# A change to a kernel

A Trainium2 kernel in Tile for eight cores. Each change is traced through the code before it is run; then its result is given, and at the end why.

## The inputs

From the reference program:

~~~python
kernel_name = 'mk_xattn_seq_d1_seqx_r4_2646a0'
~~~

The reference program's inputs, by name, type and shape, before any split over the cores:

~~~text
x: bfloat16 [2, 1024, 256]
ctx_1024: bfloat16 [2, 77, 256]
L0_xattn_sa_wq: bfloat16 [256, 256]
L0_xattn_sa_bq: bfloat16 [256]
L0_xattn_sa_wk: bfloat16 [256, 256]
L0_xattn_sa_bk: bfloat16 [256]
L0_xattn_sa_wv: bfloat16 [256, 256]
L0_xattn_sa_bv: bfloat16 [256]
L0_xattn_sa_wo: bfloat16 [256, 256]
L0_xattn_sa_bo: bfloat16 [256]
L0_xattn_ca_wq: bfloat16 [256, 256]
L0_xattn_ca_bq: bfloat16 [256]
L0_xattn_ca_wk: bfloat16 [256, 256]
L0_xattn_ca_bk: bfloat16 [256]
L0_xattn_ca_wv: bfloat16 [256, 256]
L0_xattn_ca_bv: bfloat16 [256]
L0_xattn_ca_wo: bfloat16 [256, 256]
L0_xattn_ca_bo: bfloat16 [256]
L0_xattn_ln1_g: bfloat16 [256]
L0_xattn_ln1_b: bfloat16 [256]
L0_xattn_ln2_g: bfloat16 [256]
L0_xattn_ln2_b: bfloat16 [256]
L0_xattn_ln3_g: bfloat16 [256]
L0_xattn_ln3_b: bfloat16 [256]
L0_xattn_router_w: bfloat16 [256, 8]
L0_xattn_router_b: bfloat16 [8]
L0_xattn_e_w1: bfloat16 [8, 256, 1024]
L0_xattn_e_b1: bfloat16 [8, 1024]
L0_xattn_e_w2: bfloat16 [8, 1024, 256]
L0_xattn_e_b2: bfloat16 [8, 256]
~~~

## The kernel

This version passes the check below.

~~~python
import numpy as np
import ml_dtypes
import concourse.bass as bass
import concourse.tile as tile
from concourse import mybir
BF = mybir.dt.bfloat16
F32 = mybir.dt.float32
U32 = mybir.dt.uint32
AF = mybir.ActivationFunctionType
ALU = mybir.AluOpType
D, H, HD, FF, E = 256, 16, 16, 1024, 8
SK = 77
CAP = 64
NEG = -1.0e30
def input_shard_spec():
    return {
        "x": ("core_a", None, None),
        "ctx_1024": ("core_a", None, None),
    }
def _tables():
    p = np.arange(128)
    cols = {}
    cols["i32"] = (p[:, None] == np.arange(32)[None, :]).astype(np.float32)
    cols["tri"] = (p[:, None] < p[None, :]).astype(np.float32) + 128.0 * np.eye(128)
    cols["iota"] = np.tile(128 + np.arange(CAP)[None, :], (128, 1))
    ind = np.zeros((128, 8, CAP))
    for f in range(8):
        ind[f, f, :] = 1.0
    cols["ind"] = ind.reshape(128, 8 * CAP)
    cols["mask8"] = np.where(p[:, None] // 16 == np.arange(8)[None, :], 0.25, 0.0)
    off, parts, o = {}, [], 0
    for k, v in cols.items():
        off[k] = (o, o + v.shape[1])
        o += v.shape[1]
        parts.append(v)
    tab = np.concatenate(parts, axis=1).astype(ml_dtypes.bfloat16)
    k = np.arange(128)
    msk = np.stack(
        [
            np.where((p[:, None] < 32) & (k[None, :] > 4 * p[:, None] + r), NEG, 0.0)
            for r in range(4)
        ]
    ).astype(ml_dtypes.bfloat16)
    return tab, off, msk, np.eye(128).astype(ml_dtypes.bfloat16)
def kernel(tc, ins, outs):
    nc = tc.nc
    I = {k.replace("L0_xattn_", ""): v[tuple(slice(None) for _ in v.shape)] for k, v in ins.items()}
    out = outs[0][:, :, :]
    tab_np, off, msk_np, id_np = _tables()
    tab_d = nc.inline_tensor(tab_np, name="ctab")
    msk_d = nc.inline_tensor(msk_np, name="cmask")
    id_d = nc.inline_tensor(id_np, name="cident")
    ET = mybir.EngineType
    psS_cm = tc.psum_pool(name="psS", bufs=4)
    with (
        tc.sbuf_pool(name="sb", bufs=1) as sb,
        tc.psum_pool(name="psC", bufs=1) as psC,
        tc.manual_schedule(engines={ET.Pool, ET.SP}),
    ):
        psS = psS_cm.__enter__()
        st, F, W, R = {}, {}, {}, {}
        def S(shape, dt=BF, name=None, bufs=None):
            return sb.tile(shape, dt, name=name, tag=name, bufs=bufs)
        def pbig(dt=F32, shape=(128, 512)):
            return psS.tile(list(shape), dt, name="big", tag="big")
        def pcb(dt=F32, shape=(128, 512)):
            return psC.tile(list(shape), dt, name="cb", tag="cb", bufs=2)
        def psm(shape, dt=F32, t=0):
            if t == 0:
                return psC.tile(shape, dt, name="sm", tag="sm")
            return st["psE"].tile(shape, dt, name="smb", tag="smb")
        x = I["x"][0]
        x_sb = S([128, 8, D], name="x_sb")
        xv = x.rearrange("(j p) d -> p j d", p=128)
        identt = S([128, 128], name="ident")
        ident = identt[:]
        nc.sync.dma_start(out=x_sb[:, 0:4, :], in_=xv[:, 0:4, :])
        nc.scalar.dma_start(out=identt[:], in_=id_d[:, :])
        def loadw(eng, name):
            t = S([128, 2, D], name=name)
            eng.dma_start(out=t[:], in_=I[name].rearrange("(k p) n -> p k n", p=128))
            W[name] = t
        cols = S([128, 16], name="cols")
        CN = ["sa_bq", "sa_bk", "ca_bq", "ca_bk", "ln1_g", "ln1_b", "ln2_g", "ln2_b"]
        def loadcol(eng, name):
            i = CN.index(name)
            with nc.allow_non_contiguous_dma(reason="small bias columns"):
                eng.dma_start(out=cols[:, 2 * i : 2 * i + 2], in_=I[name].rearrange("(k p) -> p k", p=128))
        def loadrow(eng, name, n=D):
            t = S([128, n], name=name + "_r")
            eng.dma_start(out=t[:], in_=I[name].unsqueeze(0).broadcast_to([128, n]))
            R[name] = t
        loadw(nc.scalar, "sa_wq")
        loadw(nc.sync, "sa_wk")
        loadcol(nc.gpsimd, "sa_bq")
        loadcol(nc.gpsimd, "sa_bk")
        tab = S([128, tab_np.shape[1]], name="tab")
        def T(k):
            return tab[:, off[k][0] : off[k][1]]
        zer = S([128, 512], name="zer")
        nc.vector.memset(zer[:], 0.0)
        dum = S([128, 1], F32, name="dum")
        nc.scalar.activation(dum[:], zer[:, 0:1], AF.Exp)
        nc.sync.dma_start(out=tab[:], in_=tab_d[:, :])
        r_act = nc.scalar.partition_id() % 4
        r_pe = nc.tensor.partition_id() % 4
        mskt = S([128, 128], name="mskt")
        nc.scalar.dma_start(out=mskt[:], in_=msk_d[bass.ds(r_act, 1)][0])
        nc.sync.dma_start(out=x_sb[:, 4:8, :], in_=xv[:, 4:8, :])
        loadw(nc.sync, "sa_wv")
        loadrow(nc.gpsimd, "sa_bv")
        xq = S([128, 2, D], name="xq")
        xqv = x.rearrange("(t p r) d -> r p t d", r=4, t=2)
        nc.scalar.dma_start(out=xq[:], in_=xqv[bass.ds(r_act, 1)][0])
        loadw(nc.sync, "sa_wo")
        ctx_sb = S([SK, D], name="ctx_sb")
        nc.sync.dma_start(out=ctx_sb[:], in_=I["ctx_1024"][0])
        for n in ["ca_wk", "ca_wv", "ca_wq", "ca_wo"]:
            loadw(nc.sync, n)
        V = S([128, 8, H, 17], name="V")
        V2 = S([SK, H, 17], name="V2")
        mhalf = S([128, 1], F32, name="mhalf")
        nc.gpsimd.memset(mhalf[:], -0.5)
        nc.gpsimd.memset(V[:, :, :, 16:17], 1.0)
        nc.gpsimd.memset(V2[:, :, 16:17], 1.0)
        loadrow(nc.gpsimd, "sa_bo")
        for n in ["ca_bk", "ca_bq", "ln1_g", "ln1_b", "ln2_g", "ln2_b"]:
            loadcol(nc.gpsimd, n)
        for n in ["ca_bv", "ln1_g", "ln1_b", "ca_bo", "ln2_g", "ln2_b", "ln3_g", "ln3_b"]:
            loadrow(nc.gpsimd, n)
        rw = S([128, 2, E], name="rw")
        nc.sync.dma_start(out=rw[:], in_=I["router_w"].rearrange("(k p) n -> p k n", p=128))
        loadrow(nc.sync, "router_b", E)
        b1t = S([128, E, 128], name="b1t")
        nc.vector.memset(b1t[:], 0.0)
        nc.sync.dma_start(out=b1t[0:8, :, :], in_=I["e_b1"].rearrange("e (f p) -> f e p", p=128))
        b1s = S([64, 128], name="b1s")
        nc.sync.dma_start(out=b1s[:], in_=I["e_b1"].rearrange("e (f p) -> (e f) p", p=128))
        w1, w2 = [], []
        for c in range(4):
            a = S([128, 2, 2, FF], name=f"w1_{c}")
            nc.sync.dma_start(out=a[:], in_=I["e_w1"][2 * c : 2 * c + 2].rearrange("e (k p) f -> p e k f", p=128))
            w1.append(a)
        b2t = S([128, 4, D], name="b2t")
        b2v = I["e_b2"].rearrange("(c h) d -> h c d", h=2)
        for hh in range(2):
            nc.sync.dma_start(out=b2t[64 * hh : 64 * hh + 64], in_=b2v[hh].unsqueeze(0).broadcast_to([64, 4, D]))
        for c in range(4):
            b = S([128, 2, 8, D], name=f"w2_{c}")
            nc.sync.dma_start(out=b[:], in_=I["e_w2"][2 * c : 2 * c + 2].rearrange("e (f p) d -> p e f d", p=128))
            w2.append(b)
        Pd = {}
        for d, nh in ((1, 4), (2, 8), (3, 16)):
            for h0 in range(0, H, nh):
                P = S([128, nh, 128], name=f"P{d}_{h0}")
                nc.vector.memset(P[:, :, 0 : 32 * d], 0.0)
                Pd[d, h0] = P
        colf = S([128, 16], F32, name="colf")
        mask8 = S([128, 8], F32, name="mask8")
        def C(name, k):
            i = 2 * CN.index(name) + k
            return colf[:, i : i + 1]
        wu = pbig()
        for i in range(6):
            nc.tensor.matmul(wu[:], zer[:, 0:128], zer[:], start=True, stop=True)
        xT = S([128, 2, 1024], name="xT")
        KT = S([128, 2, 1024], name="KT")
        QZ = S([128, 2, 2, 8, 128], name="QZ")
        Qs = S([128, 2, 2, 128], name="Qs")
        def x_transpose(hh):
            for k in range(2):
                ps = pcb(BF)
                for j in range(4):
                    nc.tensor.transpose(ps[:, j * 128 : (j + 1) * 128], x_sb[:, 4 * hh + j, k * 128 : (k + 1) * 128], ident)
                sl = slice(hh * 512, hh * 512 + 512)
                if k == 0:
                    nc.vector.tensor_copy(xT[:, k, sl], ps[:])
                else:
                    nc.scalar.copy(xT[:, k, sl], ps[:])
        def key_mm(hh, m):
            sl = slice(hh * 512, hh * 512 + 512)
            pk = pcb()
            for k in range(2):
                nc.tensor.matmul(pk[:], W["sa_wk"][:, k, m * 128 : (m + 1) * 128], xT[:, k, sl], start=(k == 0), stop=(k == 1))
            if hh == 0:
                nc.scalar.activation(KT[:, m, sl], pk[:], AF.Identity, bias=C("sa_bk", m))
            else:
                nc.vector.tensor_scalar(KT[:, m, sl], pk[:], C("sa_bk", m), None, ALU.add)
        def query_mm(t):
            ps = psm([128, 2, 128])
            for m in range(2):
                for k in range(2):
                    xTr = xT[:, k, t * 512 : (t + 1) * 512].rearrange("p (q r) -> p r q", r=4)[:, bass.ds(r_pe, 1), :]
                    nc.tensor.matmul(ps[:, m : m + 1, :], W["sa_wq"][:, k, m * 128 : (m + 1) * 128], xTr, start=(k == 0), stop=(k == 1))
            return ps
        def query_ev(t, m, ps):
            nc.vector.tensor_scalar(Qs[:, m, t, :], ps[:, m, :], C("sa_bq", m), None, ALU.add)
        def query_mask(t, m, eng):
            if eng is nc.gpsimd:
                for a in range(8):
                    eng.tensor_scalar(QZ[:, m, t, a, :], Qs[:, m, t, :], mask8[:, a : a + 1], 1.0, ALU.mult, ALU.mult)
            else:
                for h in range(2):
                    eng.tensor_tensor(QZ[:, m, t, 4 * h : 4 * h + 4], Qs[:, m, t, :].unsqueeze(1).broadcast_to([128, 4, 128]), T("mask8")[:, 4 * h : 4 * h + 4].unsqueeze(2).broadcast_to([128, 4, 128]), ALU.mult)
        def values(kb2):
            ps = pcb()
            for u in range(2):
                kb = kb2 * 2 + u
                for k in range(2):
                    nc.tensor.matmul(ps[:, 256 * u : 256 * u + 256], xT[:, k, kb * 128 : (kb + 1) * 128], W["sa_wv"][:, k, :], start=(k == 0), stop=(k == 1))
            bvb = R["sa_bv"][:].rearrange("p (h e) -> p h e", h=H)
            for u in range(2):
                nc.vector.tensor_tensor(V[:, kb2 * 2 + u, :, 0:16], ps[:, 256 * u : 256 * u + 256].rearrange("p (h e) -> p h e", h=H), bvb, ALU.add)
        def attn(t):
            nkb = 4 * t + 4
            offd = [(kb, 128, h0, 4) for h0 in range(0, H, 4) for kb in range(4 * t)]
            diag = [(4 * t, 128, h0, 4) for h0 in range(0, H, 4)]
            diag1 = [(4 * t + 1, 96, h0, 4) for h0 in range(0, H, 4)]
            if t == 0:
                units = diag[0:2] + diag1[0:2] + diag[2:4] + diag1[2:4]
            else:
                units = offd + diag + diag1
            units += [(4 * t + 2, 64, h0, 8) for h0 in (0, 8)] + [(4 * t + 3, 32, 0, 16)]
            def scores(u):
                kb, n, h0, nh = u
                dg = kb >= 4 * t
                Sp = pbig()
                i32 = T("i32").unsqueeze(1)
                o = Sp[:, 0 : nh * n].rearrange("p (a q) -> p a q", a=nh)
                for m in range(h0 // 8, (h0 + nh - 1) // 8 + 1):
                    a0 = max(h0, 8 * m)
                    a1 = min(h0 + nh, 8 * m + 8)
                    om = o[:, a0 - h0 : a1 - h0]
                    nc.tensor.matmul(om, KT[:, m, kb * 128 : (kb + 1) * 128], QZ[:, m, t, a0 - 8 * m : a1 - 8 * m, 128 - n :], start=True, stop=not dg)
                    if dg:
                        nc.tensor.matmul(om[:, :, 0:32], mskt[:], i32.broadcast_to([128, a1 - a0, 32]), start=False, stop=True)
                P = S([128, 4, 128], name="Pf", bufs=14) if n == 128 else Pd[(128 - n) // 32, h0]
                nc.scalar.activation(P[:, :, 128 - n :], o, AF.Exp)
                return P
            def pv(u, P):
                kb, n, h0, nh = u
                for a in range(nh):
                    nc.tensor.matmul(acc[:, h0 + a, :], P[:, a, :], V[:, kb, h0 + a, :], start=False, stop=(kb == nkb - 1), skip_group_check=True)
            def cost(u):
                return (u[1] * u[3] + 61) / 1200.0 + 0.01
            lag = 5 if t == 0 else 2
            N = len(units)
            Ps = [scores(u) for u in units[0:3]]
            yield 0.3
            done = 0
            i = 0
            while done < N:
                if i + 3 < N and i - done < 10:
                    Ps.append(scores(units[i + 3]))
                    if i + 4 == N:
                        st["sdone", t] = True
                    i += 1
                    adv = True
                elif i + 3 >= N and i < N:
                    i += 1
                    adv = True
                else:
                    adv = False
                if t == 0 or "accfree" in st:
                    if i >= lag and done == 0:
                        acc = psS.tile([128, H, 17], F32, name="acc", tag="acc", bufs=1)
                        st["acc", t] = acc
                        nc.tensor.matmul(acc[:], zer[:, 0:128], zer[:, 0:272].rearrange("p (h e) -> p h e", h=H), start=True, stop=False, skip_group_check=True)
                    for _ in range(2):
                        if i - done > lag or (i == N and done < N):
                            pv(units[done], Ps[done])
                            done += 1
                yield cost(units[i - 1]) if adv else 0.35
        def norm_proj(t, acc, wo, res, nm):
            rs = S([128, H], F32, name="rs" + nm)
            nc.vector.reciprocal(rs[:], acc[:, :, 16])
            on = S([128, H, HD], name="on" + nm)
            for k in range(2):
                hs = slice(8 * k, 8 * k + 8)
                nc.vector.tensor_tensor(on[:, hs, :], acc[:, hs, 0:16], rs[:, hs].unsqueeze(2).broadcast_to([128, 8, HD]), ALU.mult)
            if nm == "a0":
                st["accfree"] = True
            yield 0.9
            while "xr" not in st:
                yield 0.2
            ps = psm([128, 2, 128], BF, t=t)
            onf = on[:].rearrange("p h e -> p (h e)")
            for k in range(2):
                nc.tensor.transpose(ps[:, k, :], onf[:, k * 128 : (k + 1) * 128], ident)
            oT = S([128, 2, 128], name="oT" + nm)
            nc.vector.tensor_copy(oT[:], ps[:])
            yield 0.7
            pw = psm([128, D], t=t)
            nc.tensor.matmul(pw[:], ident, res, start=True, stop=False)
            for k in range(2):
                nc.tensor.matmul(pw[:], oT[:, k, :], wo[:, k, :], start=False, stop=(k == 1))
            st["pw"] = pw
        def ln_stats(y, nm):
            s6 = S([128, 6], F32, name="st" + nm)
            nc.vector.bn_stats(s6[:], y)
            mv = S([128, 2], F32, name="mv" + nm)
            nc.vector.bn_aggr(mv[:], s6[:])
            rstd = S([128, 1], F32, name="rstd" + nm)
            ve = S([128, 1], F32, name="ve" + nm)
            nc.vector.tensor_scalar(ve[:], mv[:, 1:2], 1e-5, None, ALU.add)
            nc.gpsimd.tensor_tensor(rstd[:], ve[:], mhalf[:], ALU.pow)
            return mv, rstd
        def ln_z(t, y, nm):
            mv, rstd = ln_stats(y[:], nm)
            z = S([128, D], name="z" + nm)
            for k in range(2):
                ks = slice(k * 128, k * 128 + 128)
                nc.vector.tensor_scalar(z[:, ks], y[:, ks], mv[:, 0:1], rstd[:], ALU.subtract, ALU.mult)
            yield 2.9
            ps = psm([128, 2, 128], BF, t=t)
            for k in range(2):
                nc.tensor.transpose(ps[:, k, :], z[:, k * 128 : (k + 1) * 128], ident)
            zT = S([128, 2, 128], name="zT" + nm)
            nc.vector.tensor_copy(zT[:], ps[:])
            st["z"] = (z, zT)
        def affine(z, g, b, nm):
            xg = S([128, D], F32, name="xg" + nm)
            nc.gpsimd.tensor_tensor(xg[:], z[:], R[g][:], ALU.mult)
            xn = S([128, D], name="xn" + nm)
            nc.gpsimd.tensor_tensor(xn[:], xg[:], b, ALU.add)
            return xn
        def cross(t, zT):
            nm = f"c{t}"
            q2 = S([128, 2, 128], name="q2" + nm)
            ps = psm([128, 2, 128], t=t)
            for m in range(2):
                for k in range(2):
                    nc.tensor.matmul(ps[:, m, :], F["wq"][:, k, m * 128 : (m + 1) * 128], zT[:, k, :], start=(k == 0), stop=(k == 1))
            for m in range(2):
                nc.vector.tensor_scalar(q2[:, m, :], ps[:, m, :], F["bq"][:, m : m + 1], None, ALU.add)
            yield 1.0
            P2 = S([SK, 16, 128], name=f"P2{t}")
            for g in range(4):
                Sp = pcb()
                for a in range(4):
                    nc.tensor.matmul(Sp[0:SK, a * 128 : (a + 1) * 128], K2[:, g // 2, 4 * (g % 2) + a, :], q2[:, g // 2, :], start=True, stop=True)
                st["lastexp"] = nc.scalar.activation(P2[:, 4 * g : 4 * g + 4, :].rearrange("p a q -> p (a q)"), Sp[0:SK], AF.Exp)
                yield 0.55 if g < 3 else 0.9
            acc = psm([128, H, 17], t=t)
            for m in range(2):
                for a in range(8):
                    nc.tensor.matmul(acc[:, m * 8 + a, :], P2[:, m * 8 + a, :], V2[:, m * 8 + a, :], start=True, stop=True)
            st["acc2"] = acc
        def route(t, z, zT, x2):
            nm = f"r{t}"
            ps = psm([128, E], t=t)
            for k in range(2):
                nc.tensor.matmul(ps[:], zT[:, k, :], F["rw"][:, k, :], start=(k == 0), stop=(k == 1))
            lg = S([128, E], F32, name="lg" + nm)
            nc.vector.tensor_tensor(lg[:], ps[:], F["rb"][:], ALU.add)
            mx = S([128, E], F32, name="mx" + nm)
            nc.vector.max(mx[:], lg[:])
            M = S([128, E], name="M" + nm)
            nc.vector.tensor_scalar(M[:], lg[:], mx[:, 1:2], None, ALU.is_ge)
            yield 0.9
            pp = psm([128, E], t=t)
            nc.tensor.matmul(pp[:], T("tri"), M[:], start=True, stop=True)
            Sel = S([128, E, CAP], name="Sel" + nm)
            for h in range(2):
                es = slice(4 * h, 4 * h + 4)
                nc.vector.tensor_tensor(Sel[:, es], T("iota").unsqueeze(1).broadcast_to([128, 4, CAP]), pp[:, es].unsqueeze(2).broadcast_to([128, 4, CAP]), ALU.is_equal)
            Xg = S([128, 2, E, CAP], name="Xg" + nm)
            st["Xg", t] = Xg
            yield 0.7
            pb = [pcb(), pcb()]
            for h in range(2):
                es = slice(4 * h, 4 * h + 4)
                cs = slice(256 * h, 256 * h + 256)
                for k in range(2):
                    nc.tensor.matmul(pb[k][:, cs], z[:, k * 128 : (k + 1) * 128], Sel[:, es].rearrange("p e s -> p (e s)"), start=True, stop=True)
                nc.vector.tensor_scalar(Xg[:, 0, es].rearrange("p e s -> p (e s)"), pb[0][:, cs], C("ln2_g", 0), C("ln2_b", 0), ALU.mult, ALU.add)
                nc.scalar.activation(Xg[:, 1, es].rearrange("p e s -> p (e s)"), pb[1][:, cs], AF.Identity, bias=C("ln2_b", 1), scale=C("ln2_g", 1))
            st["routed", t] = True
            yield 0.6
            dm = S([128, E], F32, name="dm" + nm)
            nc.vector.tensor_scalar(dm[:], mx[:], mx[:, 0:1], None, ALU.subtract)
            th = S([128, E], F32, name="th" + nm)
            nc.scalar.activation(th[:], dm[:], AF.Tanh, scale=0.5)
            yield 0.4
            num = S([128, E], F32, name="num" + nm)
            nc.vector.tensor_scalar(num[:], th[:], 1.0, None, ALU.add)
            den = S([128, E], F32, name="den" + nm)
            nc.vector.tensor_scalar(den[:], th[:], -1.0, 1.0, ALU.mult, ALU.add)
            rd = S([128, E], F32, name="rd" + nm)
            nc.vector.reciprocal(rd[:], den[:])
            ex = S([128, E], F32, name="ex" + nm)
            nc.vector.tensor_tensor(ex[:], num[:], rd[:], ALU.mult)
            yield 0.4
            sm = S([128, 1], F32, name="sm" + nm)
            nc.vector.reduce_sum(sm[:], ex[:], axis=mybir.AxisListType.X)
            rsm = S([128, 1], F32, name="rsm" + nm)
            nc.vector.reciprocal(rsm[:], sm[:])
            yield 0.3
            dd = S([128, 1], F32, name="dd" + nm)
            nc.vector.tensor_scalar(dd[:], ex[:, 1:2], ex[:, 0:1], rsm[:], ALU.subtract, ALU.mult)
            tt = S([128, 1], F32, name="tt" + nm)
            nc.scalar.activation(tt[:], dd[:], AF.Tanh, scale=-0.5)
            yield 0.5
            w2nd = S([128, 1], F32, name="wts" + nm)
            nc.vector.tensor_scalar(w2nd[:], tt[:], -0.5, 0.5, ALU.mult, ALU.add)
            f1 = S([128, E], F32, name="f1" + nm)
            nc.vector.tensor_scalar(f1[:], lg[:], mx[:, 0:1], tt[:], ALU.is_ge, ALU.mult)
            f2 = S([128, E], F32, name="f2" + nm)
            nc.vector.scalar_tensor_tensor(f2[:], M[:], w2nd[:], f1[:], ALU.mult, ALU.add)
            SW = S([128, E, CAP], name="SW" + nm)
            nc.gpsimd.tensor_tensor(SW[:], Sel[:], f2[:].unsqueeze(2).broadcast_to([128, E, CAP]), ALU.mult)
            yield 2.2
            pt = psm([128, 4, 128], BF, t=t)
            swf = SW[:].rearrange("p e s -> p (e s)")
            for c in range(4):
                nc.tensor.transpose(pt[:, c, :], swf[:, c * 128 : (c + 1) * 128], ident)
            SWT = S([128, 4, 128], name="SWT" + nm)
            nc.vector.tensor_copy(SWT[:], pt[:])
            st["SWT", t] = SWT
        def chain(t):
            yield from norm_proj(t, st["acc", t], W["sa_wo"], xr[:, t, :], f"a{t}")
            yield from ln_z(t, st["pw"], f"l1{t}")
            z1, z1T = st["z"]
            while "crossready" not in st:
                yield 0.2
            xr2 = affine(z1, "ln1_g", F["lb"][:], f"l1{t}")
            yield 0.4
            yield from cross(t, z1T)
            st["crossed", t] = True
            yield 0.5
            yield from norm_proj(t, st["acc2"], W["ca_wo"], xr2[:], f"b{t}")
            yield from ln_z(t, st["pw"], f"l2{t}")
            z2, z2T = st["z"]
            x2 = affine(z2, "ln2_g", R["ln2_b"][:], f"l2{t}")
            st["x2", t] = x2
            yield 0.4
            yield from route(t, z2, z2T, x2)
        def moe(t):
            nm = f"m{t}"
            hT = {}
            def up(e):
                c, u = divmod(e, 2)
                if u == 0:
                    hT[c] = S([128, 2, 8, CAP], name=f"hT_{c}")
                ph = psE.tile([128, 8, CAP], F32, name="ph", tag="ph", bufs=3)
                pe_bias = t == 0 or e < 3
                if pe_bias:
                    nc.tensor.matmul(ph[:].rearrange("p f s -> p (f s)"), b1t[:, e, :], T("ind"), start=True, stop=False, skip_group_check=True)
                for f in range(8):
                    for k in range(2):
                        nc.tensor.matmul(ph[:, f, :], w1[c][:, u, k, f * 128 : (f + 1) * 128], Xg[:, k, e, :], start=(k == 0 and not pe_bias), stop=(k == 1), skip_group_check=pe_bias)
                if pe_bias:
                    g = nc.scalar.activation(hT[c][:, u], ph[:], AF.Gelu)
                    if t == 0 and e == 0:
                        tc.add_manual_dep(g.ins, st["lastexp"].ins.name, mybir.DependencyInfo(mybir.DependencyClass.NoSync, mybir.DependencyReason.DATA), reason="one table switch")
                    return
                hb = S([128, 8, CAP], F32, name="hb", bufs=3)
                nc.vector.tensor_tensor(hb[:], ph[:], F["b1"][:, e * 8 : e * 8 + 8].unsqueeze(2).broadcast_to([128, 8, CAP]), ALU.add)
                nc.scalar.activation(hT[c][:, u], hb[:], AF.Gelu)
            def down(c):
                pe = psE.tile([128, D], F32, name="pe", tag="pe", bufs=1)
                for f in range(8):
                    for u in range(2):
                        nc.tensor.matmul(pe[64 * u : 64 * u + 64, :], hT[c][:, u, f, :], w2[c][:, u, f, :], start=(f == 0), stop=(f == 7), skip_group_check=True)
                eo = S([128, D], name=f"eo_{c}")
                nc.vector.tensor_tensor(eo[:], pe[:], b2t[:, c, :], ALU.add)
                return eo
            def scatter(c, eo):
                nc.tensor.matmul(st["py", t][:], st["SWT", t][:, c, :], eo[:], start=False, stop=(c == 3), skip_group_check=True)
            Xg = st["Xg", t]
            dt = 0.62
            for e in range(4):
                up(e)
                yield dt
            py = psm([128, D])
            st["py", t] = py
            nc.tensor.matmul(py[:], ident, st["x2", t][:], start=True, stop=False, skip_group_check=True)
            prev = None
            for c in range(4):
                eo = down(c)
                yield 1.2
                for e in (2 * c + 4, 2 * c + 5):
                    if e < 8:
                        up(e)
                        yield dt
                if prev is not None:
                    scatter(*prev)
                prev = (c, eo)
            yield 0.3
            scatter(*prev)
            mv, rstd = ln_stats(py[:], nm)
            t1 = S([128, D], F32, name="t1" + nm)
            nc.vector.scalar_tensor_tensor(t1[:], py[:], mv[:, 0:1], R["ln3_g"][:], ALU.subtract, ALU.mult)
            yo = S([128, D], name="yo" + nm)
            nc.vector.scalar_tensor_tensor(yo[:], t1[:], rstd[:], R["ln3_b"][:], ALU.mult, ALU.add)
            st["yo", t] = yo
        def gather(t):
            yo = st["yo", t]
            ev = S([128, 8, D], name=f"every{t}")
            with tc.collective(replica_groups=[list(range(8))], shared_outs=[ev[:]], sems=1) as cc:
                (recv,) = cc.sems
                cc.remote_dma_broadcast_einops(ev[:], yo[:], remote_sem=recv, repeat="R p f -> S p R f")
                cc.wait_inc(recv, 16, acquire=[ev[:]])
            ov = out.rearrange("b (t p r) d -> t p b (r d)", t=2, r=4)[t]
            nc.sync.dma_start(out=ov, in_=ev[:].rearrange("p (b r) d -> p b (r d)", b=2))
        xr = S([128, 2, D], name="xr")
        ctxT = S([128, 2, SK], name="ctxT")
        K2s = S([128, 2, SK], name="K2s")
        K2 = S([128, 2, 8, SK], name="K2")
        def second_half():
            pq = query_mm(1)
            query_ev(1, 0, pq)
            query_mask(1, 0, nc.vector)
            query_ev(1, 1, pq)
            query_mask(1, 1, nc.gpsimd)
            yield 1.6
            values(0)
            yield 0.8
            values(1)
            yield 1.0
            nc.vector.tensor_copy(colf[:, 4:16], cols[:, 4:16])
            F["wq"] = S([128, 2, D], name="wqf")
            F["rw"] = S([128, 2, E], name="rwf")
            F["bq"] = S([128, 2], F32, name="bqf")
            F["rb"] = S([128, E], F32, name="rbf")
            for k in range(2):
                nc.vector.tensor_scalar(F["wq"][:, k, :], W["ca_wq"][:, k, :], C("ln1_g", k), None, ALU.mult)
                nc.vector.tensor_scalar(F["rw"][:, k, :], rw[:, k, :], C("ln2_g", k), None, ALU.mult)
            for t in range(2):
                nc.gpsimd.tensor_tensor(xr[:, t, :], xq[:, t, :], R["sa_bo"][:], ALU.add)
            st["xr"] = True
            F["lb"] = S([128, D], F32, name="lb")
            ps = pcb(BF, (128, 2, 512))
            for k in range(2):
                nc.tensor.transpose(ps[:, k, 0:SK], ctx_sb[:, k * 128 : (k + 1) * 128], ident[0:SK, 0:SK])
            nc.vector.tensor_copy(ctxT[:], ps[:, :, 0:SK])
            yield 0.8
            ps = pcb()
            for m in range(2):
                for k in range(2):
                    nc.tensor.matmul(ps[:, m * 256 : m * 256 + SK], W["ca_wk"][:, k, m * 128 : (m + 1) * 128], ctxT[:, k, :], start=(k == 0), stop=(k == 1))
            for m in range(2):
                nc.vector.tensor_scalar(K2s[:, m, :], ps[:, m * 256 : m * 256 + SK], C("ca_bk", m), None, ALU.add)
            for m in range(2):
                nc.vector.tensor_tensor(K2[:, m], K2s[:, m, :].unsqueeze(1).broadcast_to([128, 8, SK]), T("mask8").unsqueeze(2).broadcast_to([128, 8, SK]), ALU.mult)
            nc.gpsimd.tensor_tensor(F["lb"][:], R["ln1_b"][:], R["ca_bo"][:], ALU.add)
            yield 0.8
            ps = pcb()
            for k in range(2):
                nc.tensor.matmul(ps[0:SK, 0:D], ctxT[:, k, :], W["ca_wv"][:, k, :], start=(k == 0), stop=(k == 1))
            nc.vector.tensor_tensor(V2[:, :, 0:16], ps[0:SK, 0:D].rearrange("p (h e) -> p h e", h=H), R["ca_bv"][0:SK, :].rearrange("p (h e) -> p h e", h=H), ALU.add)
            yield 0.8
            ps = pcb()
            cb_ = 2 * CN.index("ln1_b")
            for m in range(2):
                for k in range(2):
                    nc.tensor.matmul(ps[:, m : m + 1], W["ca_wq"][:, k, m * 128 : (m + 1) * 128], cols[:, cb_ + k : cb_ + k + 1], start=(k == 0), stop=(k == 1))
            nc.vector.tensor_tensor(F["bq"][:], ps[:, 0:2], colf[:, 4:6], ALU.add)
            cb_ = 2 * CN.index("ln2_b")
            for k in range(2):
                nc.tensor.matmul(ps[:, 256 : 256 + E], cols[:, cb_ + k : cb_ + k + 1].broadcast_to([128, 128]), rw[:, k, :], start=(k == 0), stop=(k == 1))
            nc.vector.tensor_tensor(F["rb"][:], ps[:, 256 : 256 + E], R["router_b"][:], ALU.add)
            yield 0.8
            ps = pcb(BF, (128, 2, 512))
            nc.tensor.transpose(ps[:, 0, 0:64], b1s[:], ident[0:64, 0:64])
            F["b1"] = S([128, 64], F32, name="b1c")
            nc.vector.tensor_copy(F["b1"][:], ps[:, 0, 0:64])
            st["crossready"] = True
            yield 0.8
            key_mm(1, 0)
            yield 0.8
            key_mm(1, 1)
            yield 0.9
            values(2)
            yield 0.9
            values(3)
            yield 0.9
        def run(streams, until=None):
            while streams and not (until and until()):
                s = min(streams, key=lambda v: v[0])
                try:
                    s[0] += next(s[1])
                except StopIteration:
                    streams.remove(s)
                    st["end", id(s[1])] = s[0]
                    st["now"] = s[0]
            return streams
        x_transpose(0)
        nc.vector.tensor_copy(colf[:, 0:4], cols[:, 0:4])
        pq = query_mm(0)
        query_ev(0, 0, pq)
        query_mask(0, 0, nc.vector)
        query_ev(0, 1, pq)
        query_mask(0, 1, nc.vector)
        nc.vector.tensor_copy(mask8[:], T("mask8"))
        for m in range(2):
            key_mm(0, m)
        x_transpose(1)
        a0 = attn(0)
        sh = [0.5, second_half()]
        ss = [[0.0, a0], sh]
        run(ss, lambda: ("sdone", 0) in st)
        a1 = attn(1)
        ss.append([ss[0][0] + 0.3, a1])
        run(ss, lambda: not any(v[1] is a0 for v in ss))
        c0 = [st["now"], chain(0)]
        ss.append(c0)
        run(ss, lambda: not any(v[1] is a1 for v in ss))
        now = st["now"]
        psS_cm.__exit__(None, None, None)
        with tc.psum_pool(name="psE", bufs=1, reuse_waits="tile") as psE:
            st["psE"] = psE
            ss.append([now, chain(1)])
            run(ss)
            for t in range(2):
                run([[0.0, moe(t)]])
                gather(t)
~~~

## The check

Each version is built for the chip and then run in the instruction-level simulator with its race detector on. The run must end, and the outputs must be finite and agree with the reference within bounds. A version can fail by a data race, a semaphore race, a deadlock, NaN or inf, wrong values, a read of memory that it has not written, or a refusal by the build. The simulator fills memory that was never written with NaN and refuses most reads of bytes that still belong to an earlier tile. Tile gives a tile its slot at its first write; tiles of one tag take their slots in the order in which the code first writes them, while other ready work may be reordered; a deadlock over slots is found when the kernel is built.

## Change 1, to the kernel above

~~~diff
--- before.py
+++ after.py
@@ -10,6 +10,7 @@
 ALU = mybir.AluOpType
 D, H, HD, FF, E = 256, 16, 16, 1024, 8
 SK = 77
+RS_LO, RS_HI = 1.0e-25, 1.0e25
 CAP = 64
 NEG = -1.0e30
 def input_shard_spec():
@@ -41,15 +42,18 @@
             for r in range(4)
         ]
     ).astype(ml_dtypes.bfloat16)
-    return tab, off, msk, np.eye(128).astype(ml_dtypes.bfloat16)
+    j = np.arange(512)
+    mrow = np.stack([np.where(j[None, :] > 4 * p[:, None] + r, NEG, 0.0) for r in range(4)]).astype(ml_dtypes.bfloat16)
+    return tab, off, msk, np.eye(128).astype(ml_dtypes.bfloat16), mrow
 def kernel(tc, ins, outs):
     nc = tc.nc
     I = {k.replace("L0_xattn_", ""): v[tuple(slice(None) for _ in v.shape)] for k, v in ins.items()}
     out = outs[0][:, :, :]
-    tab_np, off, msk_np, id_np = _tables()
+    tab_np, off, msk_np, id_np, mrow_np = _tables()
     tab_d = nc.inline_tensor(tab_np, name="ctab")
     msk_d = nc.inline_tensor(msk_np, name="cmask")
     id_d = nc.inline_tensor(id_np, name="cident")
+    mrow_d = nc.inline_tensor(mrow_np, name="cmrow")
     ET = mybir.EngineType
     psS_cm = tc.psum_pool(name="psS", bufs=4)
     with (
@@ -120,6 +124,8 @@
         V = S([128, 8, H, 17], name="V")
         V2 = S([SK, H, 17], name="V2")
         mhalf = S([128, 1], F32, name="mhalf")
+        onec = S([128, 1], F32, name="onec")
+        nc.gpsimd.memset(onec[:], 1.0)
         nc.gpsimd.memset(mhalf[:], -0.5)
         nc.gpsimd.memset(V[:, :, :, 16:17], 1.0)
         nc.gpsimd.memset(V2[:, :, 16:17], 1.0)
@@ -274,6 +280,7 @@
         def norm_proj(t, acc, wo, res, nm):
             rs = S([128, H], F32, name="rs" + nm)
             nc.vector.reciprocal(rs[:], acc[:, :, 16])
+            st["rs" + nm] = rs
             on = S([128, H, HD], name="on" + nm)
             for k in range(2):
                 hs = slice(8 * k, 8 * k + 8)
@@ -334,7 +341,7 @@
             for m in range(2):
                 nc.vector.tensor_scalar(q2[:, m, :], ps[:, m, :], F["bq"][:, m : m + 1], None, ALU.add)
             yield 1.0
-            P2 = S([SK, 16, 128], name=f"P2{t}")
+            P2 = S([SK, 16, 128], name="P2c")
             for g in range(4):
                 Sp = pcb()
                 for a in range(4):
@@ -346,6 +353,32 @@
                 for a in range(8):
                     nc.tensor.matmul(acc[:, m * 8 + a, :], P2[:, m * 8 + a, :], V2[:, m * 8 + a, :], start=True, stop=True)
             st["acc2"] = acc
+        def combine(mx, nm):
+            dm = S([128, E], F32, name="dm" + nm)
+            nc.vector.tensor_scalar(dm[:], mx[:], mx[:, 0:1], None, ALU.subtract)
+            th = S([128, E], F32, name="th" + nm)
+            nc.scalar.activation(th[:], dm[:], AF.Tanh, scale=0.5)
+            yield 0.4
+            num = S([128, E], F32, name="num" + nm)
+            nc.vector.tensor_scalar(num[:], th[:], 1.0, None, ALU.add)
+            den = S([128, E], F32, name="den" + nm)
+            nc.vector.tensor_scalar(den[:], th[:], -1.0, 1.0, ALU.mult, ALU.add)
+            rd = S([128, E], F32, name="rd" + nm)
+            nc.vector.reciprocal(rd[:], den[:])
+            ex = S([128, E], F32, name="ex" + nm)
+            nc.vector.tensor_tensor(ex[:], num[:], rd[:], ALU.mult)
+            yield 0.4
+            sm = S([128, 1], F32, name="sm" + nm)
+            nc.vector.reduce_sum(sm[:], ex[:], axis=mybir.AxisListType.X)
+            rsm = S([128, 1], F32, name="rsm" + nm)
+            nc.vector.reciprocal(rsm[:], sm[:])
+            yield 0.3
+            dd = S([128, 1], F32, name="dd" + nm)
+            nc.vector.tensor_scalar(dd[:], ex[:, 1:2], ex[:, 0:1], rsm[:], ALU.subtract, ALU.mult)
+            tt = S([128, 1], F32, name="tt" + nm)
+            nc.scalar.activation(tt[:], dd[:], AF.Tanh, scale=-0.5)
+            yield 0.5
+            st["tt"] = tt
         def route(t, z, zT, x2):
             nm = f"r{t}"
             ps = psm([128, E], t=t)
@@ -377,30 +410,8 @@
                 nc.scalar.activation(Xg[:, 1, es].rearrange("p e s -> p (e s)"), pb[1][:, cs], AF.Identity, bias=C("ln2_b", 1), scale=C("ln2_g", 1))
             st["routed", t] = True
             yield 0.6
-            dm = S([128, E], F32, name="dm" + nm)
-            nc.vector.tensor_scalar(dm[:], mx[:], mx[:, 0:1], None, ALU.subtract)
-            th = S([128, E], F32, name="th" + nm)
-            nc.scalar.activation(th[:], dm[:], AF.Tanh, scale=0.5)
-            yield 0.4
-            num = S([128, E], F32, name="num" + nm)
-            nc.vector.tensor_scalar(num[:], th[:], 1.0, None, ALU.add)
-            den = S([128, E], F32, name="den" + nm)
-            nc.vector.tensor_scalar(den[:], th[:], -1.0, 1.0, ALU.mult, ALU.add)
-            rd = S([128, E], F32, name="rd" + nm)
-            nc.vector.reciprocal(rd[:], den[:])
-            ex = S([128, E], F32, name="ex" + nm)
-            nc.vector.tensor_tensor(ex[:], num[:], rd[:], ALU.mult)
-            yield 0.4
-            sm = S([128, 1], F32, name="sm" + nm)
-            nc.vector.reduce_sum(sm[:], ex[:], axis=mybir.AxisListType.X)
-            rsm = S([128, 1], F32, name="rsm" + nm)
-            nc.vector.reciprocal(rsm[:], sm[:])
-            yield 0.3
-            dd = S([128, 1], F32, name="dd" + nm)
-            nc.vector.tensor_scalar(dd[:], ex[:, 1:2], ex[:, 0:1], rsm[:], ALU.subtract, ALU.mult)
-            tt = S([128, 1], F32, name="tt" + nm)
-            nc.scalar.activation(tt[:], dd[:], AF.Tanh, scale=-0.5)
-            yield 0.5
+            yield from combine(mx, nm)
+            tt = st["tt"]
             w2nd = S([128, 1], F32, name="wts" + nm)
             nc.vector.tensor_scalar(w2nd[:], tt[:], -0.5, 0.5, ALU.mult, ALU.add)
             f1 = S([128, E], F32, name="f1" + nm)
@@ -417,6 +428,25 @@
             SWT = S([128, 4, 128], name="SWT" + nm)
             nc.vector.tensor_copy(SWT[:], pt[:])
             st["SWT", t] = SWT
+            G = S([128, 73], F32, name="G")
+            nc.gpsimd.tensor_copy(G[:, 0:8], M[:])
+            for i, k in enumerate("ab"):
+                rs = st[f"rs{k}{t}"]
+                nc.gpsimd.tensor_scalar(G[:, 8 + 32 * i : 24 + 32 * i], rs[:], RS_LO, None, ALU.is_ge)
+                nc.gpsimd.tensor_scalar(G[:, 24 + 32 * i : 40 + 32 * i], rs[:], RS_HI, None, ALU.is_le)
+            ms = S([128, 1], F32, name="ms")
+            nc.vector.reduce_sum(ms[:], M[:], axis=mybir.AxisListType.X)
+            nc.gpsimd.tensor_scalar(G[:, 72:73], ms[:], 2.0, None, ALU.is_equal)
+            pf = psm([1, 73], t=t)
+            nc.tensor.matmul(pf[:], onec[:], G[:], start=True, stop=True)
+            ok = S([1, 73], F32, name="ok")
+            nc.vector.tensor_scalar(ok[:, 0:8], pf[:, 0:8], CAP + 0.5, None, ALU.is_le)
+            nc.vector.tensor_scalar(ok[:, 8:73], pf[:, 8:73], 127.5, None, ALU.is_ge)
+            okm = S([1, 1], F32, name="okm")
+            nc.vector.tensor_reduce(okm[:], ok[:], axis=mybir.AxisListType.X, op=ALU.min)
+            oki = S([1, 1], mybir.dt.int32, name=f"oki{t}")
+            nc.vector.tensor_copy(oki[:], okm[:])
+            st["ok", t] = oki
         def chain(t):
             yield from norm_proj(t, st["acc", t], W["sa_wo"], xr[:, t, :], f"a{t}")
             yield from ln_z(t, st["pw"], f"l1{t}")
@@ -472,7 +502,7 @@
             for e in range(4):
                 up(e)
                 yield dt
-            py = psm([128, D])
+            py = psm([128, D], t=t)
             st["py", t] = py
             nc.tensor.matmul(py[:], ident, st["x2", t][:], start=True, stop=False, skip_group_check=True)
             prev = None
@@ -494,6 +524,138 @@
             yo = S([128, D], name="yo" + nm)
             nc.vector.scalar_tensor_tensor(yo[:], t1[:], rstd[:], R["ln3_b"][:], ALU.mult, ALU.add)
             st["yo", t] = yo
+        def drain(g):
+            for _ in g:
+                pass
+        def exact_tile(t):
+            psE = st["psE"]
+            def row_max(parts, n):
+                mx = S([128, 2], F32, name="emx")
+                for c, p in enumerate(parts):
+                    nc.vector.reduce_max(mx[:, c : c + 1], p[:, 0:n], axis=mybir.AxisListType.X)
+                mm = S([128, 1], F32, name="emm")
+                nc.vector.reduce_max(mm[:], mx[:, 0 : len(parts)], axis=mybir.AxisListType.X)
+                nm = S([128, 1], F32, name="enm")
+                nc.vector.tensor_scalar(nm[:], mm[:], -1.0, None, ALU.mult)
+                return nm
+            mrow = S([128, 512], name="mrow")
+            nc.scalar.dma_start(out=mrow[:], in_=mrow_d[bass.ds(r_act, 1)][0])
+            acc = psE.tile([128, H, 17], F32, name="pe", tag="pe", bufs=1)
+            for h in range(H):
+                m, a = divmod(h, 8)
+                sc = []
+                for c in range(t + 1):
+                    s = pcb()
+                    nc.tensor.matmul(s[:], QZ[:, m, t, a, :], KT[:, m, 512 * c : 512 * c + 512], start=True, stop=(c < t))
+                    if c == t:
+                        nc.tensor.matmul(s[:], ident, mrow[:], start=False, stop=True)
+                    sc.append(s)
+                nm = row_max(sc, 512)
+                for c in range(t + 1):
+                    P = S([128, 4, 128], name="Pf", bufs=14)
+                    nc.scalar.activation(P[:].rearrange("p a q -> p (a q)"), sc[c][:], AF.Exp, bias=nm[:])
+                    pt = psE.tile([128, 4, 128], BF, name="ph", tag="ph", bufs=3)
+                    for j in range(4):
+                        nc.tensor.transpose(pt[:, j, :], P[:, j, :], ident)
+                    PT = S([128, 4, 128], name="Pf", bufs=14)
+                    nc.vector.tensor_copy(PT[:], pt[:])
+                    for j in range(4):
+                        kb = 4 * c + j
+                        nc.tensor.matmul(acc[:, h, :], PT[:, j, :], V[:, kb, h, :], start=(kb == 0), stop=(kb == 4 * t + 3), skip_group_check=True)
+            drain(norm_proj(0, acc, W["sa_wo"], xr[:, t, :], f"a{t}"))
+            drain(ln_z(0, st["pw"], f"l1{t}"))
+            z1, z1T = st["z"]
+            xr2 = affine(z1, "ln1_g", F["lb"][:], f"l1{t}")
+            q2 = S([128, 2, 128], name=f"q2c{t}")
+            ps = psm([128, 2, 128])
+            for m in range(2):
+                for k in range(2):
+                    nc.tensor.matmul(ps[:, m, :], F["wq"][:, k, m * 128 : (m + 1) * 128], z1T[:, k, :], start=(k == 0), stop=(k == 1))
+            for m in range(2):
+                nc.vector.tensor_scalar(q2[:, m, :], ps[:, m, :], F["bq"][:, m : m + 1], None, ALU.add)
+            acc2 = psE.tile([128, H, 17], F32, name="pe", tag="pe", bufs=1)
+            for h in range(H):
+                m, a = divmod(h, 8)
+                s = pcb()
+                nc.tensor.matmul(s[:, 0:SK], q2[:, m, :], K2[:, m, a, :], start=True, stop=True)
+                nm = row_max([s], SK)
+                P = S([128, 4, 128], name="Pf", bufs=14)
+                nc.scalar.activation(P[:, 0, 0:SK], s[:, 0:SK], AF.Exp, bias=nm[:])
+                pt = psE.tile([128, 4, 128], BF, name="ph", tag="ph", bufs=3)
+                nc.tensor.transpose(pt[0:SK, 0, :], P[:, 0, 0:SK], ident)
+                PT = S([128, 4, 128], name="Pf", bufs=14)
+                nc.vector.tensor_copy(PT[0:SK, 0, :], pt[0:SK, 0, :])
+                nc.tensor.matmul(acc2[:, h, :], PT[0:SK, 0, :], V2[:, h, :], start=True, stop=True)
+            drain(norm_proj(0, acc2, W["ca_wo"], xr2[:], f"b{t}"))
+            drain(ln_z(0, st["pw"], f"l2{t}"))
+            z2, z2T = st["z"]
+            x2 = affine(z2, "ln2_g", R["ln2_b"][:], f"l2{t}")
+            x2T = S([128, 2, 128], name=f"oTb{t}")
+            for k in range(2):
+                nc.vector.tensor_scalar(x2T[:, k, :], z2T[:, k, :], C("ln2_g", k), C("ln2_b", k), ALU.mult, ALU.add)
+            nm = f"r{t}"
+            ps = psm([128, E])
+            for k in range(2):
+                nc.tensor.matmul(ps[:], z2T[:, k, :], F["rw"][:, k, :], start=(k == 0), stop=(k == 1))
+            lg = S([128, E], F32, name="lg" + nm)
+            nc.vector.tensor_tensor(lg[:], ps[:], F["rb"][:], ALU.add)
+            mx = S([128, E], F32, name="mx" + nm)
+            nc.vector.max(mx[:], lg[:])
+            drain(combine(mx, nm))
+            tt = st["tt"]
+            io = T("iota")[:, 0:8]
+            oh = []
+            cur = lg
+            for i in range(2):
+                ge = S([128, E], F32, name=f"ege{i}")
+                nc.vector.tensor_scalar(ge[:], cur[:], mx[:, i : i + 1], -1000.0, ALU.is_ge, ALU.mult)
+                ix = S([128, E], F32, name="eix")
+                nc.vector.tensor_tensor(ix[:], ge[:], io, ALU.add)
+                mi = S([128, 1], F32, name="emi")
+                nc.vector.tensor_reduce(mi[:], ix[:], axis=mybir.AxisListType.X, op=ALU.min)
+                o = S([128, E], F32, name=f"eoh{i}")
+                nc.vector.tensor_scalar(o[:], ix[:], mi[:], None, ALU.is_equal)
+                oh.append(o)
+                if i == 0:
+                    cur = S([128, E], F32, name="ecur")
+                    nc.vector.scalar_tensor_tensor(cur[:], o[:], -3.0e38, lg[:], ALU.mult, ALU.add)
+            wt = S([128, 2], F32, name="ewt")
+            nc.vector.tensor_scalar(wt[:, 0:1], tt[:], 0.5, 0.5, ALU.mult, ALU.add)
+            nc.vector.tensor_scalar(wt[:, 1:2], tt[:], -0.5, 0.5, ALU.mult, ALU.add)
+            f1 = S([128, E], F32, name="f1" + nm)
+            nc.vector.tensor_scalar(f1[:], oh[1][:], wt[:, 1:2], None, ALU.mult)
+            f2 = S([128, E], F32, name="f2" + nm)
+            nc.vector.scalar_tensor_tensor(f2[:], oh[0][:], wt[:, 0:1], f1[:], ALU.mult, ALU.add)
+            ac = S([128, D], F32, name=f"xgl1{t}")
+            nc.vector.tensor_copy(ac[:], x2[:])
+            tmp = S([128, D], F32, name=f"xgl2{t}")
+            for e in range(E):
+                c, u = divmod(e, 2)
+                b2r = S([128, 512], name="mrow")
+                nc.sync.dma_start(out=b2r[:, 0:D], in_=I["e_b2"][e : e + 1, :].broadcast_to([128, D]))
+                hx = S([128, 8, 128], name=f"P2_{8 * (e % 2)}")
+                for g in range(2):
+                    ph = psE.tile([128, 4, 128], F32, name="ph", tag="ph", bufs=3)
+                    for j in range(4):
+                        f = 4 * g + j
+                        for k in range(2):
+                            nc.tensor.matmul(ph[:, j, :], w1[c][:, u, k, f * 128 : (f + 1) * 128], x2T[:, k, :], start=(k == 0), stop=(k == 1))
+                    for j in range(4):
+                        f = 4 * g + j
+                        nc.scalar.activation(hx[:, f, :], ph[:, j, :], AF.Gelu, bias=F["b1"][:, e * 8 + f : e * 8 + f + 1])
+                pe = psE.tile([128, D], F32, name="pe", tag="pe", bufs=1)
+                for f in range(8):
+                    nc.tensor.matmul(pe[:], hx[:, f, :], w2[c][:, u, f, :], start=(f == 0), stop=(f == 7))
+                nc.vector.tensor_tensor(tmp[:], pe[:], b2r[:, 0:D], ALU.add)
+                nc.vector.scalar_tensor_tensor(ac[:], tmp[:], f2[:, e : e + 1], ac[:], ALU.mult, ALU.add)
+            mv, rstd = ln_stats(ac[:], f"m{t}")
+            t1 = S([128, D], F32, name=f"t1m{t}")
+            nc.vector.scalar_tensor_tensor(t1[:], ac[:], mv[:, 0:1], R["ln3_g"][:], ALU.subtract, ALU.mult)
+            nc.vector.scalar_tensor_tensor(st["yo", t][:], t1[:], rstd[:], R["ln3_b"][:], ALU.mult, ALU.add)
+        def guard(t):
+            ok = nc.values_load(st["ok", t][0:1, 0:1], min_val=0, max_val=1)
+            with tc.If(ok < 1):
+                exact_tile(t)
         def gather(t):
             yo = st["yo", t]
             ev = S([128, 8, D], name=f"every{t}")
@@ -612,6 +774,12 @@
             st["psE"] = psE
             ss.append([now, chain(1)])
             run(ss)
-            for t in range(2):
-                run([[0.0, moe(t)]])
-                gather(t)
+            run([[0.0, moe(0)]])
+            m1 = moe(1)
+            for _ in range(4):
+                next(m1)
+            guard(0)
+            gather(0)
+            drain(m1)
+            guard(1)
+            gather(1)
~~~

### Trace

1. The hunks in order.
 - RS_LO and RS_HI: constants.
 - `_tables` gains `mrow`, [4,128,512] bf16, stored as `cmrow`.
 - `onec`: a new [128,1] F32 tile, set by Pool.
 - `norm_proj` keeps `rs` in `st`.
 - `P2{t}` becomes the one tag `P2c`.
 - `combine` is taken out of `route`.
 - The tail of `route` adds `G`, `ms`, `pf` (tag sm or smb), `ok`, `okm`, `oki{t}`.
 - `py` takes `t=t`, so tile 1 uses smb.
 - `drain`, `exact_tile` and `guard` are new, and exact_tile reuses the tags pe, ph, cb, sm, Pf, `P2_0`, `P2_8`, `xgl1{t}` and others.
 - The end runs moe(0), four steps of moe(1), guard(0), gather(0), the rest of moe(1), guard(1), gather(1).

2. Space. One `P2` of 16*128*2 = 4096 B per partition goes. New: `mrow` 1024, `G` 292, `ok` 292, and about eighteen tiles of at most 32 B, near 600. Net use falls. PSUM: psC has cb 2 + sm 1, psE has smb 1 + ph 3 + pe 1, which is 8 banks, and no new tag is added. Closed.

3. `P2c` has one slot. Could cross(1) take it, or fill both cb slots, while cross(0) still needs cb? Stream times:
 - a0 ends near 6. chain(0) starts there and takes 0.9, 0.7 and 2.9 to about 10.4. `crossready` is set near 8.
 - cross(0) then runs 0.4 + 1.0 + 3*0.55 + 0.9, to about 14.4, where its acc matmuls are written.
 - attn(1) starts near 4.2 with 27 units, 23 at 0.4875 and 4 at 0.381, so it ends near 18. Only then is chain(1) appended, and its cross is about five later, near 22.8.

 All reads of the first P2c are therefore written before the first write of the second, with a margin of several units. No cycle.

4. `combine` passes its result through `st["tt"]`. Could the other chain overwrite it? The last `yield 0.5` precedes `st["tt"] = tt`, and `tt = st["tt"]` follows with no yield between. Names keep the `nm` suffix. Closed.

5. `G` coverage. Columns 0:8 come from M. For i=0, 8:24 and 24:40; for i=1, 40:56 and 56:72; then 72:73. All 73 are written before `nc.tensor.matmul(pf[:], onec[:], G[:]...)`. The keys `rsa0`, `rsb0`, `rsa1`, `rsb1` match `"rs" + nm`, and each tile has its own tag, so it is still the live tile. Pool reads only SBUF (M, rs, ms), which matters as the Trainium skill's PSUM page bars it from PSUM. The matmul is fp32 by fp32, K=128, M=1, N=73, giving 292 B in one bank. VectorE reads pf and writes `ok` in both ranges 0:8 and 8:73.

6. Shared `G`, `ms`, `ok` and `okm` between the chains: the block after `st["SWT", t] = SWT` has no yield, so one chain writes it whole. The Pool order is G(0), then G(1), and G(0)'s reader depends on nothing later. The sm slot: pt is released by the SWT copy before pf is written. Closed.

7. What value does the guard read? A sum over 128 partitions of flags is 128 when all hold, against 127.5; expert counts must be at most 64.5, which is what CAP=64 slots hold. Where they hold, `oki` is 1, and the tensor_copy from F32 to int32 of 1.0 is exact. `values_load` is given 0 to 1. The passing kernel agrees with the reference, so overflow or a zero denominator is not expected; a tied logit would only send the tile to the exact path. That path must still be buildable and right.

8. Slots held at guard(0). Four `next` calls on moe(1) stop after up(3)'s yield, before `py = psm([128, D], t=t)`. So hT_0 and hT_1 are held; each ph is freed by its Gelu or by the hb add; pe has not been taken by tile 1; smb is idle. exact_tile(0) uses sm, cb, ph and pe, all free once their tiles' own readers, all written before the guard, end. py(0) sat in sm and its last reader is t1. hT is not touched by exact_tile. With `py` left on sm, nothing would have been held here either. No slot cycle is found.

9. exact_tile's attention, t=0: one s per head. t=1: sc[0] and sc[1] occupy both cb slots, and the next head waits for their Exp. Chunk c<t has start and stop True; chunk c==t adds `ident` by `mrow` with start False. mrow masks j > 4p+r, the query position within the tile. For head h, kb runs 0 to 4t+3 with `start=(kb == 0)`. The PSUM page says first_mm clears bits over the whole bank but not data; heads run one after another, so a finished head keeps its data and an open one keeps its bits. For h=0, 7 and 15 the columns are disjoint, ending at 16*17*4 = 1088 B. V column 16 is the ones column, so acc[:,:,16] is the row sum. P and PT take two of 14 Pf slots each trip.

10. Cross in exact_tile: s is [128,77] from q2[:,m] and K2; P[:,0,0:77] is fully written, transposed to pt[0:77,0,:] in BF, copied, and multiplied by V2 (77 partitions). The bf16 transpose writes 128 even, contiguous columns, so the paired-word rule does no harm. No unwritten part is read.

11. Experts: hx takes tags `P2_0` and `P2_8`, made by `name=f"P{d}_{h0}"` with d=2, same shape [128,8,128], last read in attn(1). All 8 f rows are written before `pe`. In ph each j finishes both k before the next start. b2r reuses the `mrow` tag, and only 0:D is written and read; the first b2r write comes after the last mrow read. `ac` and `tmp` use `xgl1{t}` and `xgl2{t}`, whose last readers (the affine adds) are done. The one-hot choice adds 128..135 (exact in bf16) to 0 or -1000, so the minimum is the first maximum. Weights are (1+tt)/2 and (1-tt)/2, matching f1+w2nd.

12. Does writing `st["yo", t]` inside the branch race with the gather? It is the same tile object, written after moe and read by the broadcast after the If, so Tile records both. When the branch is skipped the bytes are those from moe. Tile treats an If as one unit. In guard(1), drain(m1) has ended every use of pe, ph and smb.

13. Does delaying gather(0) after four ups harm Pool's or SP's manual order? Pool's list gets the branch's items and then the collective; up(0..3) has no Pool work. moe(1)'s ln_stats on Pool is written after gather(0)'s wait, which needs only peers' gather(0), and all cores write it in the same order. No cycle.

14. Register use: `r_act` is used by the mrow load from the same scalar queue that computed it and that used it for mskt. The Trainium skill does not say how registers live across a branch; the printed lines show no rewrite of it.

15. No certain fault is found. The riskiest new access is the reuse of pe, ph and sm by exact_tile(0) in the middle of moe(1). It is closed by the four-step stop before `py` and `down(0)`. The remaining doubt is how the builder treats the conditional under the manual schedule. The forecast is a pass.

Verdict before the run: it passes the check (chance of passing: 77 in 100).

### Result

The version passed the check.

## Why change 1 passed

A near version deadlocked:

~~~text
concourse.bass_interp.DeadlockException: Deadlock detected!
Tile hT_0_2213 (needed by I-1480, BassTileConditionalBlock from kernel.py::657) is waiting for a slot of tag 'hT_0' (without tag= or offset=, a tile's tag is its name) of pool 'sb' (bufs=1); all of that tag's slots are held by hT_0_1387.
If the tiles on a line above must be live at the same time, raise bufs= for their tag or give some of them another tag.
Core 0, ins I-2544, InstRemoteDMABroadcastHostgenTriggerAnt from kernel.py::662 deadlocked waiting for instruction I-1480, BassTileConditionalBlock from kernel.py::657 to start in instruction I-2544
[cut]
~~~

From that version to this one:

~~~diff
--- before.py
+++ after.py
@@ -634,5 +634,5 @@
                 b2r = S([128, 512], name="mrow")
                 nc.sync.dma_start(out=b2r[:, 0:D], in_=I["e_b2"][e : e + 1, :].broadcast_to([128, D]))
-                hx = S([128, 8, 128], name=f"hT_{e % 4}")
+                hx = S([128, 8, 128], name=f"P2_{8 * (e % 2)}")
                 for g in range(2):
                     ph = psE.tile([128, 4, 128], F32, name="ph", tag="ph", bufs=3)
~~~

The riskiest spot is `guard(0)`, which writes `exact_tile(0)` while `moe(1)` is suspended after four `next(m1)` calls. At that point `hT_0` and `hT_1` of tile 1 are allocated and written by `up(0)` to `up(3)`, but their reader, `down(0)` and `down(1)`, is written only in `drain(m1)`, after the guard. Each of those tags has one slot, so nothing inside the conditional may take one.

The printed line `hx = S([128, 8, 128], name=f"P2_{8 * (e % 2)}")` takes the `P2_0` and `P2_8` tags instead. Those tiles came from the `Pd` loop with the same shape, and their last readers are the `pv` matmuls of `attn(1)`, written before the guard.

The near version used `name=f"hT_{e % 4}"`. Its message says the conditional block needs `hT_0` while `hT_0_1387` holds the only slot. By the order of the code that is tile 1's `hT[0]`, the last `hT_0` tile written before the block. The block, one unit to the scheduler, cannot start until the readers of that tile finish. `down(0)`, which reads it, cannot go first, because its `pe` tile follows the block's `pe` tiles in a tag of one slot. The broadcast, after the block, is reported waiting on it too. The deciding rule comes from the message and the one-slot pool. PSUM tags `ph`, `pe` and `sm` are free at the same point: each `ph` is read out within `up`, the stop precedes `down(0)`, and `sm` was last used by tile 0's `py`, whose readers are in `moe(0)`, while tile 1's `py` goes to `smb`.

On a chip. No chip run of this version is shown, and a pass in the simulator leaves that open.

The trace in hindsight. The forecast was right. Step 8 decided it together with step 11: step 8 lists `hT_0` and `hT_1` as held and says "hT is not touched by exact_tile", which is exactly what separates this version from the deadlocked one; step 11 places `hx` in `P2_0` and `P2_8`. 

Step 15 names "the reuse of pe, ph and sm" as the riskiest access; the near run shows the danger lay in the tag chosen for `hx`. Step 8's "With `py` left on sm, nothing would have been held here either" agrees with the stop before `py`.

Step 15 credits the stop before `py` for `sm` too, but tile 1's `py` is in `smb`, so that stop does not decide `sm`. Step 13 reaches the right end but treats `gather(0)`'s wait as something `moe(1)`'s `ln_stats` on Pool stands behind: by default `cc.wait_inc` executes nothing and holds no engine, and this core's later accesses of `ev` wait for the count. Step 3's stream times were estimates. Step 14 rested on unseen register handling; the pass settles that the build accepts it. Whether the run took the exact arm is not shown, so the pass does not show that the values of that arm are right.

To carry over. When a block that is scheduled as one unit is written in the middle of a suspended producer, list the one-slot tags whose readers are written after the block, and check that no tile inside the block takes one of them.
